# A change to a kernel

A Trainium2 kernel in raw Bass. Each change is traced through the code before it is run; then its result is given, and at the end why.

## The kernel

This version passes the check below. Parts that the changes do not touch are left out, as marked.

~~~python
from collections import namedtuple
from contextlib import ExitStack, contextmanager
import concourse.bass as bass
from concourse import mybir
F32, F16 = mybir.dt.float32, mybir.dt.float16
I32 = mybir.dt.int32
ALU = mybir.AluOpType
ACT = mybir.ActivationFunctionType
AX = mybir.AxisListType.X
P = 128
N = 3125
E = 100000
C = 96
NT = -(-N // P)
NP = NT * P
LAST = N - (NT - 1) * P
G = 5
NG = NT // G
# ... lines 19 to 21 left out
W = 16
NW = -(-N // W)
# ... lines 24 to 30 left out
CODES = NT * W
# ... lines 32 to 37 left out
QUAD = 4
# ... lines 39 to 44 left out
BY_ACT = (2, 4, 3)
LATER = 2
STATS_FIRST = 5
# ... lines 48 to 53 stand in the diff
    def value(self):
        return self.n if self.reg is None else self.reg * self.per + self.n
    def __call__(self, ins):
        ins.then_inc(self.sem, 1)
        self.n += 1
        self.eng.wait_ge(self.sem, self.value())
    def lag(self, ins):
        ins.then_inc(self.sem, 1)
        self.n += 1
        self.eng.wait_ge(self.sem, self.value() - 1)
    def later(self, ins):
        ins.then_inc(self.sem, 1)
        self.n += 1
    def all(self):
        self.eng.wait_ge(self.sem, self.value())
# ... lines 69 to 73 left out
def semaphores(nc, k, phase, names):
    held = namedtuple(phase, names)(*[nc.alloc_semaphore(f"{phase}_{n}") for n in names.split()])
# ... lines 76 to 81 left out
            yield c, inner.enter_context(nc.Block())
def flat(ap):
    return ap.rearrange("p a b -> p (a b)")
# ... lines 85 to 90 stand in the diff
        _, starts = nc.values_load_multi_w_load_instructions(
            k.start_i[0:1, some[0]:some[-1] + 1], engines=[engine], min_val=0, max_val=STEP * EP * NS,
            skip_runtime_bounds_check_because="a start is STEP times a count of at most EP * NS samples")
        for w, start in zip(some, starts):
            i = w - FIRST[load]
            eng.dma_start(keys[2 * i:2 * i + 2, load % 2, :], d.keys[:, bass.ds(start, WE)]).then_inc(landed, 16)
def build_adjacency(nc, k, d, c):
    def sb(name, shape, dt):
        return c.enter_context(nc.sbuf_tensor(name, shape, dt))
    def sem(name):
        k.held.append(nc.alloc_semaphore(name))
        return k.held[-1]
# ... lines 103 to 106 left out
    rows_iota = sb("rows_iota", [P, P], F16)
    codes_iota = sb("codes_iota", [P, CODES + 2], F16)
    bound = sb("bound", [P, NW], F16)
    hot_row = sb("hot_row", [P, 2, QUAD * WT, P], F16)
    hot_code = sb("hot_code", [P, 2, QUAD * sum(WIDE)], F16)
    negative = sb("negative", [P, 2, MOST], F32)
    distance = sb("distance", [P, 2, QUAD, WIDE[-1]], F16)
# ... lines 114 to 119 stand in the diff
    missed = k.start_i[0:1, 0:1]
    def early(t, dt, n):
        return k.ADJ[0:EP, t, 0:2 * n].bitcast(dt)
    dst, src, row_i, tile_i = (early(t, I32, EF) for t in range(4))
    dst_scaled, row_f, code_f = (early(t, F32, EF) for t in range(4, 7))
    below = [k.ADJ[0:EP, 7 + s, 0:NS // SLICES * NW] for s in range(SLICES)]
    pads = k.ADJ[0:1, 7 + SLICES, 0:4 * (LEAD + WE)].bitcast(F32).rearrange("p (e n) -> p e n", e=2)
    counts = c.enter_context(nc.psum_tensor("counts", [P, 2 * HELD, 512], F32))
    keys_ps = c.enter_context(nc.psum_tensor("keys_ps", [P, 512], F32))
    degree_ps = c.enter_context(nc.psum_tensor("degree_ps", [P, 512], F32))
    count_ps, total_ps = degree_ps[0:1, 0:NW], keys_ps[0:1, 0:NT]
    dst_in, src_in, x_in, keys_out = sem("dst_in"), sem("src_in"), sem("x_in"), sem("keys_out")
    pads_ready, x_pad, iotas, idents = sem("pads_ready"), sem("x_pad"), sem("iotas"), sem("idents")
    scaled_ready, rows_ready, rows_f_ready, codes_ready = (
        sem("scaled_ready"), sem("rows_ready"), sem("rows_f_ready"), sem("codes_ready"))
    below_ready, count_ready, starts_ready = sem("below_ready"), sem("count_ready"), sem("starts_ready")
    window_in = [sem(f"window_in{n}") for n in range(len(LOADS))]
    keys_turned, keys_unpacked = sem("keys_turned"), sem("keys_unpacked")
    hot_ready, counted, stored = sem("hot_ready"), sem("counted"), sem("stored")
    distance_ready, act_hot_ready = sem("distance_ready"), sem("act_hot_ready")
# ... lines 140 to 145 stand in the diff
        sem("g_keys_in"), sem("g_hot_ready"), sem("g_counted"), sem("g_window_done"), sem("g_stored"), sem("g_degree_ready"))
    block = c.enter_context(nc.Block())
    at_code = [QUAD * sum(WIDE[:b]) for b in range(WT + 1)]
# ... lines 149 to 164 left out
    def _(sp):
# ... lines 166 to 171 left out
        for g in range(NG):
            full = min((g + 1) * G, NT - 1)
            sp.dma_start(k.X[:, g * G:full, :], d.x[g * G * P:full * P, :].rearrange("(t p) f -> p t f", p=P)).then_inc(x_in, 16)
        sp.dma_start(k.X[0:LAST, NT - 1, :], d.x[(NT - 1) * P:N, :]).then_inc(x_in, 16)
# ... lines 176 to 194 left out
    def _(pool):
        chain = Chain(pool, pool_chain)
# ... lines 197 to 201 left out
        pool.iota(own[:, :], pattern=[[CODES // 2 * QUAD, MOST // QUAD], [0, WT], [CODES // 2, QUAD]], base=0,
# ... lines 203 to 205 left out
        chain(pool.iota(codes_iota[:, :], pattern=[[1, CODES + 2]], base=0, channel_multiplier=0,
                        allow_small_or_imprecise_dtypes=True))
        pool.tensor_scalar(codes_iota[:, :], codes_iota[:, :], HALF, None, ALU.mult).then_inc(iotas, 1)
# ... lines 209 to 214 stand in the diff
        chain = Chain(dve, dve_chain)
        dve.memset(pads[:, 0, :], -1.0).then_inc(pads_ready, 1)
        dve.memset(pads[:, 1, 0:LEAD], -1.0).then_inc(pads_ready, 1)
        dve.memset(pads[:, 1, LEAD:], HALF * NT * (N + P)).then_inc(pads_ready, 1)
        dve.memset(k.X[:, NT - 1, :], 0.0).then_inc(x_pad, 1)
        chain(dve.memset(k.ones_h[:, :], 1.0))
        chain(dve.memset(k.ones[:, :], 1.0))
# ... lines 222 to 259 left out
        def hot(load, q):
# ... lines 261 to 268 left out
            for b in range(WT - 1):
                at = first + b * QUAD
# ... lines 271 to 283 left out
        chain.later(dve.tensor_tensor(k.mean0[:, :], half_mean[0], half_mean[1], ALU.add))
        chain.later(dve.tensor_tensor(part_sum[:, :], half_mean[0], half_mean[1], ALU.subtract))
        chain(dve.tensor_tensor(k.var0[:, :], half_sum[0], half_sum[1], ALU.add))
        chain.later(dve.tensor_scalar(k.mean0[:, :], k.mean0[:, :], 0.5, None, ALU.mult))
        chain(nc.vector.scalar_tensor_tensor(out=part_sum[:, :], in0=part_sum[:, :], scalar=C / 4, in1=part_sum[:, :],
# ... lines 289 to 302 stand in the diff
        chain(dve.tensor_reduce(total[:, :], total_ps, axis=AX, op=ALU.add))
# ... lines 304 to 309 stand in the diff
            dve.sem_inc(g_counted, 2)
            dve.wait_ge(g_keys_in, 32)
            chain(dve.tensor_copy(g_row, g_row_f))
            chain(dve.tensor_scalar(g_code, g_code, HALF * CODES, None, ALU.add))
            with dve.Fori(0, NW) as w:
# ... lines 315 to 318 left out
                with dve.Fori(0, batches // 2) as r:
                    for b in range(2):
                        dve.wait_ge(g_counted, w * batches + r * 2 + (b + 1))
                        dve.tensor_tensor(g_hot_row[b], rows_iota[0:EP, :].unsqueeze(1).to_broadcast([EP, WT, P]),
                                          g_row[:, bass.ds(r * 2 * WT + b * WT, WT)].unsqueeze(2).to_broadcast([EP, WT, P]),
                                          ALU.is_equal)
                        chain.all()
                        for j in range(WT):
                            last = dve.tensor_scalar(g_hot_code[b][:, j, :], codes_iota[0:EP, 0:CODES],
                                                     g_code[:, bass.ds(r * 2 * WT + (b * WT + j), 1)], None, ALU.is_equal)
# ... lines 329 to 339 stand in the diff
        def keep_busy(times):
            for _ in range(times):
                nc.tensor.matmul(keys_ps[:, 0:NW], bound[:, 0:P], bound[:, :], start=True, stop=True)
# ... lines 343 to 376 left out
            last.then_inc(counted, 1)
        def degree(p):
# ... lines 379 to 385 stand in the diff
        turn(1)
        for load in range(len(LOADS)):
# ... lines 388 to 397 left out
        pe.wait_ge(out_deg_ready, 1)
        nc.tensor.matmul(total_ps, k.ones[:, 0:1], k.out_deg[:, :], start=True, stop=True).then_inc(total_ready, 1)
        pe.wait_ge(flag_ready, 1)
        again = pe.value_load(missed, min_val=0, max_val=1)
        with pe.If(again):
# ... lines 403 to 405 left out
            with pe.Fori(0, NW) as w:
                pe.wait_ge(g_stored, w + 1)
                clear(counts[:, 0, 0:CODES])
                with pe.Fori(0, batches // 2) as r:
                    for b in range(2):
                        pe.wait_ge(g_hot_ready, w * batches + r * 2 + (b + 1))
                        for j in range(WT):
                            last = nc.tensor.matmul(counts[:, 0, 0:CODES], g_hot_row[b][:, j, :], g_hot_code[b][:, j, :],
                                                    start=False, stop=False)
# ... lines 415 to 421 stand in the diff
    def _(act):
        for part, array in zip((src[0:EVEN, :], src[EVEN:EP, :]), pieces(d.src)):
            act.dma_start(part, array).then_inc(src_in, 16)
        act.preload_act_table(ACT.Copy)
        act.wait_ge(dst_in, 32)
        nc.scalar.activation(dst_scaled, dst, ACT.Copy, scale=HALF * NT).then_inc(scaled_ready, 1)
        act.wait_ge(rows_ready, 1)
        nc.scalar.activation(row_f, row_i, ACT.Copy).then_inc(rows_f_ready, 1)
# ... lines 430 to 443 left out
        def distances(load, q):
# ... lines 445 to 447 left out
            for w in range(QUAD):
                at = (q - quads(load)[0]) * QUAD + w
                nc.scalar.activation(distance[:, q % 2, w, :], codes_iota[:, FROM[-1]:CODES], ACT.Abs,
                                     bias=negative[:, load % 2, at:at + 1]).then_inc(distance_ready, 1)
# ... lines 452 to 462 left out
        for p in range(PAIRS):
# ... lines 464 to 468 left out
            nc.scalar.activation(k.ADJ[:, :, 2 * p * W:2 * (p + 1) * W].rearrange("p t (b o) -> p t b o", o=W),
                                 counts_of(2 * (p % HELD), 2), ACT.Copy, scale=UNIT).then_inc(stored, 1)
        act.preload_act_table(ACT.Sqrt)
        act.wait_ge(clipped, 1)
        nc.scalar.activation(k.roots[:, :, :], k.clipped[:, :, :], ACT.Sqrt).then_inc(rooted, 1)
# ... lines 474 to 476 left out
        with act.If(again):
            act.sem_inc(g_stored, 1)
            with act.Fori(0, NW) as w:
                act.wait_ge(g_window_done, w + 1)
                nc.scalar.activation(k.ADJ[:, :, bass.ds(w * W, W)].unsqueeze(2),
                                     counts_of(0, 1), ACT.Copy, scale=UNIT).then_inc(g_stored, 1)
            act.wait_ge(g_stored, NW + 1)
            act.wait_ge(g_clipped, 1)
            nc.scalar.activation(k.roots[:, :, :], k.clipped[:, :, :], ACT.Sqrt).then_inc(g_rooted, 1)
PARTS = 2
SCALE = 2048.0
ONE = PARTS * C
YC = ONE + 2
CHUNK = 4
CW = CHUNK * P
BC = C + 1
BIG = 3.0e38
BN_EPS = GN_EPS = 1e-5
def tiles(ap, g, n=G):
    return ap[:, g * n:(g + 1) * n, :] if isinstance(g, int) else ap[:, bass.ds(g * n, n), :]
def group(ap, g):
    return ap[:, g * G:(g + 1) * G]
def across(ap):
    return ap.unsqueeze(2).to_broadcast([P, ap.shape[1], C])
def down(ap, n=NT):
# ... lines 502 to 508 stand in the diff
    for g in range(NG):
        pe.wait_ge(y_ready, g + 1)
        for j in range(G):
            if g == 0 and drained is not None:
                pe.wait_ge(drained, NT - G + j + 1)
            for i in range(g * G, (g + 1) * G):
                last = product(j, i)
            if g == NG - 1:
# ... lines 517 to 529 stand in the diff
    nc.scalar.activation(part(y, 0, g), tiles(k.H, g), ACT.Copy, scale=SCALE).then_inc(high, 1)
def dve_low(nc, k, dve, g, high, y_ready, y):
    dve.wait_ge(high, g + 1)
    nc.vector.scalar_tensor_tensor(out=part(y, 1, g), in0=tiles(k.H, g), scalar=SCALE, in1=part(y, 0, g), op0=ALU.mult,
                                   op1=ALU.subtract).then_inc(y_ready, 1)
def row_statistics(nc, k, dve, s, j):
# ... lines 536 to 538 left out
    dve.bn_stats(k.row_stats[:, j % 2, :], k.X[:, j, :]).then_inc(s.row_measured, 1)
# ... lines 540 to 542 left out
def row_variance(nc, k, dve, s, g):
    dve.wait_ge(s.row_moments, G * (g + 1))
    dve.tensor_scalar(group(k.row_dev, g), tiles(k.moments, g)[:, :, 1], LN_EPS, None, ALU.add).then_inc(s.variance, 1)
def row_scales(nc, k, dve, s, g):
    dve.wait_ge(s.deviation, g + 1)
    dve.reciprocal(group(k.row_scale, g), group(k.row_dev, g)).then_inc(s.row_scale, 1)
    dve.wait_ge(s.row_scale, g + 1)
    nc.vector.scalar_tensor_tensor(out=group(k.row_shift, g), in0=tiles(k.moments, g)[:, :, 0], scalar=-1.0,
                                   in1=group(k.row_scale, g), op0=ALU.mult, op1=ALU.mult).then_inc(s.row_shift, 1)
def act_row_deviation(nc, k, act, s, g):
    act.wait_ge(s.variance, g + 1)
    nc.scalar.activation(group(k.row_dev, g), group(k.row_dev, g), ACT.Sqrt).then_inc(s.deviation, 1)
# ... lines 555 to 565 left out
def turned_at(t, n=1):
    at = (NT - G + t) * P % (BANKS * 512)
# ... lines 568 to 575 left out
        last = nc.tensor.transpose(flat(k.ps[0:C, :, :])[:, a:z], k.H[:, t, :], k.ident[:, :])
        if t % CHUNK == CHUNK - 1 or t == NT - 1:
            last.then_inc(tiles_turned, 1)
def measure(nc, k, dve, tiles_turned, measured, n):
    nodes = min(CHUNK * P, N - n * CHUNK * P)
    at = turned_at(n * CHUNK)[0]
    dve.wait_ge(tiles_turned, n + 1)
    dve.bn_stats(k.column_stats[:, n, :], flat(k.ps[0:C, :, :])[:, at:at + nodes]).then_inc(measured, 1)
# ... lines 584 to 586 left out
def convolutions(nc, k, d, c, block):
    s = semaphores(nc, k, "c1", "chain vectors columns centred value high "
                   "y_ready summed emptied in_clipped in_root factor h_ready tiles_turned measured var_h dev_h affine gated back")
    u = semaphores(nc, k, "c2", "value high y_ready summed emptied added biased next_high next_y " + ROW_NAMES)
    w = semaphores(nc, k, "weights", "loads turned copied")
# ... lines 592 to 597 left out
    turned, logits = k.ps[0:C, 3, 256:256 + 2 * C], k.ps[0:C, 3, 256 + 2 * C:260 + 2 * C]
    k.weights_copied = w.copied
    k.att_weights = c.enter_context(nc.sbuf_tensor("att_weights", [C, C + 2], F32))[:, :], k.att_weights_2
    k.y_ready, k.drained, k.normal_rows = u.next_y, u.emptied, u.normal
# ... lines 602 to 612 left out
        sp.wait_ge(s.vectors, 2 * 16)
        sp.wait_ge(s.columns, 2 * 16)
        sp.wait_ge(w.loads, 6 * 16)
# ... lines 616 to 634 stand in the diff
        def degrees(n, first, end):
            dve.wait_ge(s.emptied, 2 * end)
            chain(dve.tensor_scalar(k.in_deg[:, first:end], k.in_deg[:, first:end], 1.0, None, ALU.max))
            dve.reciprocal(k.inv_deg[:, first:end], k.in_deg[:, first:end]).then_inc(s.in_clipped, 1)
        def finish(n, first, end):
            dve.wait_ge(s.in_root, n + 1)
            chain(dve.reciprocal(k.in_norm[:, first:end], k.in_norm[:, first:end]))
            dve.tensor_scalar(k.in_norm[:, first:end], k.in_norm[:, first:end], 1 / (SCALE * UNIT), None, ALU.mult).then_inc(s.factor, 1)
# ... lines 643 to 648 left out
        for j in range(NT):
# ... lines 650 to 652 left out
            add_parts(nc, k, tiles(k.H, j, 1), j % G).then_inc(s.emptied, 1)
            nc.vector.tensor_copy(k.in_deg[:, j:j + 1], k.ps[:, j % G, ONE:ONE + 1]).then_inc(s.emptied, 1)
# ... lines 655 to 670 left out
        dve.wait_ge(w.turned, 4)
        for n in range(2):
            dve.tensor_copy(k.att_weights[n][:, 0:C], turned[:, n * C:(n + 1) * C]).then_inc(w.copied, 1)
            dve.tensor_copy(k.att_weights[n][:, C:C + 2], logits[:, 2 * n:2 * n + 2]).then_inc(w.copied, 1)
# ... lines 675 to 678 left out
        for g in range(NG):
            dve.wait_ge(s.back, g + 1)
            dve.tensor_tensor(tiles(k.H, g), back(g), across(group(k.out_norm, g)), ALU.mult).then_inc(u.value, 1)
# ... lines 682 to 684 left out
        dve.tensor_tensor(k.X[:, :, :], k.X[:, :, :], down(bias2), ALU.add).then_inc(u.biased, 1)
        dve.wait_ge(u.biased, 1)
        def update(j):
            dve.wait_ge(u.emptied, j + 1)
            nc.vector.scalar_tensor_tensor(out=k.X[:, j, :], in0=k.H[:, j, :], scalar=k.in_norm[:, j:j + 1], in1=k.X[:, j, :],
                                           op0=ALU.mult, op1=ALU.add).then_inc(u.added, 1)
        for j in range(NT + 6):
            if j < NT:
                dve.wait_ge(u.summed, j + 1)
                add_parts(nc, k, tiles(k.H, j, 1), j % G).then_inc(u.emptied, 1)
# ... lines 695 to 704 left out
            if (j - 6) % G == G - 1 and 0 <= j - 6 < NT - G:
                dve_low(nc, k, dve, (j - 6) // G, u.next_high, u.next_y, k.Y2)
        dve_low(nc, k, dve, NG - 1, u.next_high, u.next_y, k.Y2)
# ... lines 708 to 714 stand in the diff
            nc.scalar.activation(k.in_norm[:, first:end], k.in_deg[:, first:end], ACT.Sqrt).then_inc(s.in_root, 1)
        act.wait_ge(s.var_h, 1)
        nc.scalar.activation(dev, var, ACT.Sqrt).then_inc(s.dev_h, 1)
# ... lines 718 to 728 left out
        for g in range(NG):
            if g + 2 < NG:
                gate(g + 2)
            act.wait_ge(u.value, g + 1)
# ... lines 733 to 740 left out
    def _(pe):
        def turn(j):
            for at, first, end in BN_TURN_AT:
                if j == at:
                    if end > CHUNK * 3:
                        pe.wait_ge(s.emptied, 2 * (NT - G + (end - CHUNK * 3) // CHUNK))
# ... lines 747 to 752 left out
        pe.wait_ge(s.emptied, 2 * NT)
        for n in range(2):
            nc.tensor.transpose(turned[:, n * C:(n + 1) * C], w_in[:, n, :], k.ident[0:C, 0:C]).then_inc(w.turned, 1)
            nc.tensor.matmul(logits[:, 2 * n:2 * n + 2], w_in[:, n, :], a_in[:, n, :], start=True, stop=True).then_inc(w.turned, 1)
        pe.wait_ge(s.h_ready, NT)
        turn_tiles(nc, k, pe, s.tiles_turned, NT - 1, NT)
        for g in range(NG):
            pe.wait_ge(s.gated, g + 1)
            if g >= 2:
                pe.wait_ge(u.value, g - 1)
# ... lines 763 to 765 left out
        pe.wait_ge(u.value, NG)
        pe.wait_ge(w.copied, 4)
        pe_aggregate(k, nc, pe, u, k.Y, u.y_ready, 1, ONE, lambda j: None)
def sage(nc, k, d, c, block):
    names = "high summed emptied agg_ready turned copied product added "
    s = semaphores(nc, k, "sg1", names + "chain inputs parts_ready total_ready bound bound_root weights relu biased")
    u = semaphores(nc, k, "sg2", names + "y_ready stored x_stored adj_stored " + ROW_NAMES)
    ends = [0]
    def work(rows, cols):
        ends.append(ends[-1] + cols)
        return k.work[0:rows, ends[-2]:ends[-1]]
    A = work(P, 3 * C).rearrange("p (a f) -> p a f", f=C)
    HT = work(C, 4 * P)
    w_squares, HT = HT[:, 0:2 * C], HT.rearrange("p (a q) -> p a q", a=2)
    w1, w2 = (work(C, 2 * C) for n in range(2))
    b1, b2 = (work(P, C) for n in range(2))
# ... lines 782 to 787 stand in the diff
        sp.dma_start(w1[:, C:2 * C], d.W_self1).then_inc(s.inputs, 16)
        sp.dma_start(b1_column[:, :], d.b1.rearrange("(f a) -> f a", a=1)).then_inc(s.inputs, 16)
        load_rows(sp, [(b1, d.b1), (b2, d.b2)], s.inputs)
        sp.dma_start(w2[:, 0:C], d.W_neigh2).then_inc(s.inputs, 16)
        sp.dma_start(w2[:, C:2 * C], d.W_self2).then_inc(s.inputs, 16)
        for g in range(NG):
            sp.dma_start(d.kept_adj[g * G * P:(g + 1) * G * P, :].rearrange("(t p) q -> p t q", p=P), tiles(k.ADJ, g)).then_inc(u.adj_stored, 16)
        for g in range(NG):
            sp.wait_ge(u.normal, G * (g + 1))
            sp.dma_start(tiles(d.residual, g), tiles(k.H, g)).then_inc(u.stored, 16)
            if g == NG - 2:
                sp.wait_ge(u.added, NT)
                sp.dma_start(d.kept_x, k.X).then_inc(u.x_stored, 16)
        sp.wait_ge(s.inputs, 7 * 16)
    @block.vector
    def _(dve):
        chain = Chain(dve, s.chain)
# ... lines 805 to 808 left out
        nc.vector.scalar_tensor_tensor(out=parts[:, 0:1], in0=parts[:, 0:1], scalar=2.0 * C, in1=parts[:, 1:2],
                                       op0=ALU.mult, op1=ALU.add).then_inc(s.parts_ready, 1)
        def weights():
            dve.wait_ge(s.total_ready, 1)
            dve.tensor_scalar(size[:, 0:1], k.ps[:, PRODUCT, 0:1], 2.0, 1e-30, ALU.mult, ALU.add).then_inc(s.bound, 1)
            dve.wait_ge(s.bound_root, 1)
            chain(dve.reciprocal(size[:, 2:3], size[:, 1:2]))
            chain(dve.tensor_scalar(b1[:, :], b1[:, :], size[:, 2:3], None, ALU.mult))
            dve.tensor_scalar(w1[:, :], w1[:, :], size[0:C, 2:3], None, ALU.mult).then_inc(s.weights, 1)
            dve.tensor_scalar(w2[:, :], w2[:, :], size[0:C, 1:2], None, ALU.mult).then_inc(s.weights, 1)
        def mean_of(j, v):
            out = A[:, j % 3, :]
            dve.wait_ge(v.summed, j + 1)
            if j >= 3:
                dve.wait_ge(v.turned, j - 2)
            add_parts(nc, k, A[:, j % 3:j % 3 + 1, :], j % G).then_inc(v.emptied, 1)
            dve.wait_ge(v.emptied, j + 1)
            dve.tensor_scalar(out, out, k.inv_deg[:, j:j + 1], 1 / (SCALE * UNIT), ALU.mult, ALU.mult).then_inc(v.agg_ready, 1)
# ... lines 827 to 837 stand in the diff
                g = j - BIASED_FROM
                if g == 0:
                    dve.wait_ge(k.normal_rows, NT)
                dve.tensor_tensor(tiles(k.X, g), tiles(k.X, g), down(b2[:, :], G), ALU.add).then_inc(s.biased, 1)
            if j >= 2 * G and j % G == 0:
                dve_low(nc, k, dve, j // G - 2, s.high, u.y_ready, k.Y)
        dve_low(nc, k, dve, NG - 1, s.high, u.y_ready, k.Y)
        dve.wait_ge(s.biased, NG)
        def output_2(j):
            dve.wait_ge(u.product, j + 1)
            dve.tensor_tensor(k.X[:, j, :], k.X[:, j, :], k.ps[:, PRODUCT + j % 2, 0:C], ALU.add).then_inc(u.added, 1)
# ... lines 849 to 862 left out
    def _(act):
        act.wait_ge(s.bound, 1)
        nc.scalar.activation(size[:, 1:2], size[:, 0:1], ACT.Sqrt).then_inc(s.bound_root, 1)
        def copy_turned(j, v):
# ... lines 867 to 873 stand in the diff
            act.wait_ge(s.relu, g + 1)
            act_high(nc, k, g, s.high, k.Y)
# ... lines 876 to 887 left out
        act_normalise_rows(nc, k, act, u, NG - 1)
    @block.tensor
# ... lines 890 to 899 stand in the diff
                pe.wait_ge(v.added, j - 1)
            bank = k.ps[:, PRODUCT + j % 2, 0:C]
            nc.tensor.matmul(bank, HT[:, j % 2, 0:P], w[:, 0:C], start=True, stop=False)
# ... lines 903 to 912 stand in the diff
                    pe.wait_ge(s.weights, 2)
# ... lines 914 to 922 stand in the diff
def load_destinations(k, d, sp, ch, done):
    sp.dma_start(k.spare[:, ch % 2 * G * P:(ch % 2 + 1) * G * P].rearrange("p (t q) -> p t q", q=P),
                 d.a_dst[ch * G:(ch + 1) * G, :].unsqueeze(0).to_broadcast([P, G, P])).then_inc(done, 16)
def prepare_attention(nc, k, d, c, block, name, layer):
    first = layer == 0
    s = semaphores(nc, k, name, "chain turned copied leaked product emptied_d emptied_a exp_ready t_ready high_ready low_ready "
                   "sized ad_turned ad_copied ad_stored row_0 row_1 extremes ex_turned ex_diag ex_rows")
    weights = k.att_weights[layer]
# ... lines 931 to 934 left out
    HT = [k.spare[0:C, a * G * P:(a + 1) * G * P] for a in range(2)]
# ... lines 936 to 948 left out
    def _(sp):
        sp.wait_ge(s.ad_copied, 1)
        sp.dma_start(d.a_dst, HT[0][0:NT, 0:P]).then_inc(s.ad_stored, 16)
# ... lines 952 to 957 left out
    def _(dve):
        chain = Chain(dve, s.chain)
        def evict(g):
            dve.wait_ge(s.product, g + 1)
            dve.tensor_copy(group(k.a_d, g), products(g)[:, :, C + 1])
            dve.tensor_copy(group(k.a_s, g), products(g)[:, :, C]).then_inc(s.emptied_d, 1)
        def scaled(g):
# ... lines 965 to 968 left out
            if g == 0 and first:
                dve.wait_ge(s.turned, 2)
# ... lines 971 to 975 left out
        def low(g):
            for a in range(2):
                dve.wait_ge(s.high_ready, 2 * g + a + 1)
                into = tiles(features[a], g)
                nc.vector.scalar_tensor_tensor(out=into[:, :, BC:2 * BC], in0=scratch[a], scalar=FEATURE_SCALE, in1=into[:, :, 0:BC],
                                               op0=ALU.mult, op1=ALU.subtract).then_inc(s.low_ready, 1)
# ... lines 982 to 989 left out
        def leaky(g):
            dve.wait_ge(s.copied, g + 1)
# ... lines 992 to 1021 left out
        dve.tensor_scalar(ext[0:4, 5:9], k.ident[0:4, 0:4], ext[0:4, 4:5], None, ALU.mult).then_inc(s.ex_diag, 1)
# ... lines 1023 to 1029 left out
    def _(act):
        if first:
            act.preload_act_table(ACT.Exp)
        def factor(g):
            act.wait_ge(s.emptied_d, g + 1)
            for a, scale in ((0, 1.0), (1, SLOPE)):
                nc.scalar.activation(group(factors[a], g), group(k.a_s, g), ACT.Exp, scale=scale).then_inc(s.exp_ready, 1)
        def empty(g):
            act.wait_ge(s.product, g + 1)
            nc.scalar.activation(tiles(k.Hg, g)[:, :, 0:C], products(g)[:, :, 0:C], ACT.Copy).then_inc(s.emptied_a, 1)
        def high(g):
            if g == 0 and first:
                act.wait_ge(k.x_stored, 16)
            for a in range(2):
                act.wait_ge(s.t_ready, 2 * g + a + 1)
                nc.scalar.activation(tiles(features[a], g)[:, :, 0:BC], scratch[a], ACT.Copy, scale=FEATURE_SCALE).then_inc(s.high_ready, 1)
# ... lines 1046 to 1077 left out
    def _(pe):
# ... lines 1079 to 1085 left out
        def multiply(g):
# ... lines 1087 to 1090 left out
            for t in range(G):
                last = nc.tensor.matmul(k.ps[:, 4 + g % 2, t * (C + 2):(t + 1) * (C + 2)], HT[g % len(HT)][:, t * P:(t + 1) * P],
                                        weights, start=True, stop=True)
# ... lines 1094 to 1115 left out
BANKS, FIRST_BANK = 8, 4
# ... lines 1117 to 1121 left out
MASK = G * P // 2
SLOT = MOST_TILES * MASK
# ... lines 1124 to 1132 left out
def turn_chunk(k, d, sp, m, first=0, end=NG):
# ... lines 1134 to 1136 left out
def attend(nc, k, d, name, b, last=False, passed=()):
    with ExitStack() as c:
# ... lines 1139 to 1151 left out
        def cols(ch, n):
# ... lines 1153 to 1291 left out
        parts = dead[:, 2 * SLOT:2 * SLOT + G * 2 * BC].rearrange("p (t f) -> p t f", f=2 * BC)
# ... lines 1293 to 1316 left out
        def step_of(x):
            at = (x - (end_of(unit_at[x]) - units[unit_at[x]][2])) * MASK
# ... lines 1319 to 1509 left out
        chain = Chain(dve, s.chain)
# ... lines 1511 to 1514 left out
        chain.later(nc.vector.scalar_tensor_tensor(out=offset, in0=mean, scalar=unit, in1=less, op0=ALU.mult, op1=ALU.add))
# ... lines 1516 to 1530 left out
def last_norm(nc, k, d, c, block):
    s = semaphores(nc, k, "last", "scaled raised lifted bent added measured row_moments variance deviation row_scale row_factor row_shift "
                   "normal high y_ready unscaled summed emptied final stored")
    R = k.R
    held = flat(k.H[:, :, :])
    turned = [held[0:C, g * G * P:(g + 1) * G * P] for g in range(3)] + [k.spare[0:C, g * G * P:(g + 1) * G * P] for g in range(2)]
# ... lines 1537 to 1544 left out
    def _(dve):
# ... lines 1546 to 1568 left out
        def scales(g):
# ... lines 1570 to 1572 left out
            dve.tensor_tensor(group(k.row_scale, g), group(k.row_dev, g), group(k.dis, g), ALU.mult).then_inc(s.row_scale, 1)
            dve.wait_ge(s.row_scale, g + 1)
            nc.vector.scalar_tensor_tensor(out=group(k.row_shift, g), in0=tiles(k.moments, g)[:, :, 0], scalar=-1.0,
                                           in1=group(k.row_scale, g), op0=ALU.mult, op1=ALU.mult).then_inc(s.row_shift, 1)
        def low(g):
            dve.wait_ge(s.high, g + 1)
            nc.vector.scalar_tensor_tensor(out=part(k.Y, 1, g), in0=tiles(R, g), scalar=SCALE, in1=part(k.Y, 0, g), op0=ALU.mult,
                                           op1=ALU.subtract).then_inc(s.y_ready, 1)
# ... lines 1581 to 1598 left out
        dve.tensor_scalar(k.inv_deg[:, :], k.dis[:, :], 1 / (SCALE * UNIT), None, ALU.mult).then_inc(s.unscaled, 1)
        dve.wait_ge(s.unscaled, 1)
        def final(j):
            dve.wait_ge(s.emptied, j + 1)
            nc.vector.scalar_tensor_tensor(out=k.X[:, j, :], in0=k.H[:, j, :], scalar=k.inv_deg[:, j:j + 1], in1=k.X[:, j, :],
                                           op0=ALU.mult, op1=ALU.add).then_inc(s.final, 1)
        for j in range(NT):
            dve.wait_ge(s.summed, j // 2 + 1)
            nc.vector.tensor_reduce(tiles(k.H, j, 1), sums(j).rearrange("p (q f) -> p f q", q=PARTS), axis=AX,
                                    op=ALU.add).then_inc(s.emptied, 1)
# ... lines 1609 to 1612 left out
    def _(act):
# ... lines 1614 to 1618 left out
        def rows(g):
# ... lines 1620 to 1624 left out
            nc.scalar.activation(part(k.Y, 0, g), tiles(R, g), ACT.Copy, scale=SCALE).then_inc(s.high, 1)
# ... lines 1626 to 1632 left out
    def _(pe):
# ... lines 1634 to 1643 left out
        def product(j, i):
            a, m = j // G, i // G
            at = m * G * P + j % G * P
            return nc.tensor.matmul(sums(j), k.ADJ[:, a * G + i % G, at:at + P], k.Y[:, i, 0:ONE],
                                    start=i == 0 and j % 2 == 0, stop=i == NT - 1 and (j % 2 == 1 or j == NT - 1))
        def over_chunk(m, first, end):
            pe.wait_ge(k.adj_turned[m], NG * 16)
            pe.wait_ge(s.y_ready, m + 1)
# ... lines 1652 to 1672 left out
        for j in range(2 * AT_ONCE, NT):
            if j % 2 == 0:
                pe.wait_ge(s.emptied, j - 2 * AT_ONCE + 2)
# ... lines 1676 to 1680 left out
    def _(sp):
        turn_chunk(k, d, sp, NG - 2, HELD_BACK)
        turn_chunk(k, d, sp, NG - 1)
        for first, end in zip((0, *ENDS), ENDS):
            sp.wait_ge(s.final, end)
            if end < NT:
                sp.dma_start(d.out[first * P:end * P, :].rearrange("(t p) f -> p t f", p=P), k.X[:, first:end, :]).then_inc(s.stored, 16)
        sp.dma_start(d.out[(NT - 1) * P:N, :], k.X[0:LAST, NT - 1, :]).then_inc(s.stored, 16)
# ... lines 1689 to 1691 left out
def network(nc, d):
    with ExitStack() as c:
        def sb(name, shape, dt):
            return c.enter_context(nc.sbuf_tensor(name, shape, dt))
        k = OnChip()
        k.held = []
        k.ADJ = sb("adjacency", [P, NT, NP], F16)
        x_memory = sb("x_sb", [P, NT * BC], F32)
        k.X = x_memory[:, 0:NT * C].rearrange("p (t f) -> p t f", f=C)
        k.G1 = x_memory[:, :].bitcast(F16).rearrange("p (t f) -> p t f", f=2 * BC)
        k.ident, k.ident_h, k.loops_h = sb("ident", [P, P], F32), sb("ident_h", [P, P], F16), sb("loops_h", [P, P], F16)
        k.ones, k.ones_h = sb("ones", [P, P], F32), sb("ones_h", [P, 2], F16)
# ... lines 1704 to 1713 stand in the diff
        k.x_memory = x_memory
        y32 = sb("y_sb", [P, NT * (C + 2) + 2 * G * P + 2 * C], F32)[:, :]
        k.Y = y32[:, 0:NT * YC // 2].bitcast(F16).rearrange("p (t f) -> p t f", f=YC)
# ... lines 1717 to 1725 left out
        k.Y2 = k.loose[:, 0:NT * ONE // 2].bitcast(F16).rearrange("p (t f) -> p t f", f=ONE)
# ... lines 1727 to 1735 left out
        k.ps = c.enter_context(nc.psum_tensor("banks", [P, 8, 512], F32))
# ... lines 1737 to 1783 left out
~~~

## The check

Each version is built for the chip and then run in the instruction-level simulator with its race detector on. The run must end, and the outputs must be finite and agree with the reference within bounds. A version can fail by a data race, a semaphore race, a deadlock, NaN or inf, wrong values, a read of memory that it has not written, or a refusal by the build. The simulator fills memory that was never written with NaN and refuses most reads of bytes that still belong to an earlier tile. The race detector takes semaphore waits and drains, with what follows from them, as order. Queue order serves between TensorE's matmuls and transposes, except in the row-tile case below; on another engine it does not order a compute instruction's write after an earlier compute instruction's read, whatever the distance. It also counts as data races, when nothing orders them, two engines on one PSUM bank and 32-partition quadrant, reads included; two matmuls from different row tiles of one tiling mode into one bank and quadrant; and two Pool instructions in which different Q7 cores both read or both write the same 16 partitions, the cores being counted from each operand's start partition. A wait on an engine's compute instruction covers its earlier compute instructions. Most reads of SBUF or PSUM bytes last written under another tensor's name are refused, padding included.

## Change 1, to the kernel above

~~~diff
--- before.py
+++ after.py
@@ -48,6 +48,7 @@
 BUSY_FIRST, BUSY_NEXT = 60, 45
 UNIT = 0.25
 LN_EPS = 1e-5
+CENTRED = 3
 class Chain:
     def __init__(self, eng, sem):
         self.eng, self.sem, self.n, self.reg, self.per = eng, sem, 0, None, 0
@@ -85,6 +86,12 @@
 def pieces(array):
     return (array[0:EVEN * EF].rearrange("(p f) -> p f", p=EVEN),
             array[EVEN * EF:E].rearrange("(p f) -> p f", p=EP - EVEN))
+def centre_rows(nc, k, dve, g, centred):
+    return dve.tensor_tensor(tiles(k.H, g), tiles(k.X, g), across(group(k.mean0, g)), ALU.subtract).then_inc(centred, 1)
+def value_rows(nc, k, dve, g, value):
+    return nc.vector.scalar_tensor_tensor(out=tiles(k.H, g), in0=tiles(k.H, g), scalar=0.0,
+                                          in1=across(group(k.roots[:, 1, :], g)),
+                                          op0=ALU.max, op1=ALU.mult).then_inc(value, 1)
 def load_windows(nc, k, d, eng, engine, load, keys, windows, landed):
     for at in range(0, len(windows), ADDRESSES):
         some = windows[at:at + ADDRESSES]
@@ -114,6 +121,7 @@
     node_stats = sb("node_stats", [P, NT, 6], F32)
     part_sum = sb("part_sum", [P, NT], F32)
     zeros = sb("zeros", [P, P], F16)
+    per_edge = sb("per_edge", [P, P], F16)
     sample_i = sb("sample_i", [P, NS], I32)
     sample = sb("sample", [P, NS, 2], F16)
     total = sb("total", [1, 1], F32)
@@ -140,6 +148,7 @@
     stats_ready = sem("stats_ready")
     degree_ready, out_deg_ready, total_ready, flag_ready = (
         sem("degree_ready"), sem("out_deg_ready"), sem("total_ready"), sem("flag_ready"))
+    centred, valued, g_centred = sem("centred"), sem("valued"), sem("g_centred")
     clipped, rooted, g_clipped, g_rooted = sem("clipped"), sem("rooted"), sem("g_clipped"), sem("g_rooted")
     dve_chain, pool_chain = sem("dve_chain1"), sem("pool_chain1")
     g_keys_in, g_hot_ready, g_counted, g_window_done, g_stored, g_degree_ready = (
@@ -209,6 +218,7 @@
         pool.wait_ge(idents, 1)
         pool.tensor_copy(k.ident_h[:, :], k.ident[:, :]).then_inc(idents, 1)
         pool.tensor_scalar(k.loops_h[:, :], k.ident[:, :], UNIT, None, ALU.mult)
+        pool.tensor_scalar(per_edge[:, :], k.ident[:, :], 1 / UNIT, None, ALU.mult)
         pool.memset(zeros[:, :], 0.0).then_inc(idents, 1)
     @block.vector
     def _(dve):
@@ -289,14 +299,15 @@
                                              op0=ALU.mult, op1=ALU.mult))
         chain(dve.tensor_tensor(k.var0[:, :], k.var0[:, :], part_sum[:, :], ALU.add))
         chain(dve.tensor_scalar(k.var0[:, :], k.var0[:, :], 1.0 / C, LN_EPS, ALU.mult, ALU.add))
+        for g in range(CENTRED):
+            centre_rows(nc, k, dve, g, centred)
         def degrees():
-            chain(dve.tensor_reduce(k.out_deg[:, :], degree_ps[:, 0:CODES].rearrange("p (t w) -> p t w", w=W), axis=AX, op=ALU.add))
+            return dve.tensor_reduce(k.out_deg[:, :], degree_ps[:, 0:CODES].rearrange("p (t w) -> p t w", w=W), axis=AX, op=ALU.add)
         def products_of_norms(done):
             chain(dve.tensor_scalar(k.clipped[:, 0, :], k.out_deg[:, :], 1.0, None, ALU.max))
             dve.tensor_tensor(k.clipped[:, 1, :], k.clipped[:, 0, :], k.var0[:, :], ALU.mult).then_inc(done, 1)
         dve.wait_ge(degree_ready, 1)
-        degrees()
-        dve.tensor_scalar(k.out_deg[:, :], k.out_deg[:, :], 1 / UNIT, None, ALU.mult).then_inc(out_deg_ready, 1)
+        degrees().then_inc(out_deg_ready, 1)
         dve.wait_ge(out_deg_ready, 1)
         products_of_norms(clipped)
         dve.wait_ge(total_ready, 1)
@@ -304,6 +315,8 @@
         dve.tensor_scalar(missed, total[:, :], float(E), None, ALU.is_lt).then_inc(flag_ready, 1)
         dve.wait_ge(rooted, 1)
         chain(dve.reciprocal(k.roots[:, :, :], k.roots[:, :, :]))
+        dve.wait_ge(centred, 1)
+        value_rows(nc, k, dve, 0, valued)
         dve.wait_ge(flag_ready, 1)
         again = dve.value_load(missed, min_val=0, max_val=1)
         with dve.If(again):
@@ -329,11 +342,15 @@
                         last.then_inc(g_hot_ready, 1)
             chain.end(NW)
             dve.wait_ge(g_degree_ready, 1)
-            degrees()
-            chain(dve.tensor_scalar(k.out_deg[:, :], k.out_deg[:, :], 1 / UNIT, None, ALU.mult))
+            chain(degrees())
             products_of_norms(g_clipped)
+            dve.wait_ge(valued, 1)
+            centre_rows(nc, k, dve, 0, g_centred)
             dve.wait_ge(g_rooted, 1)
             chain(dve.reciprocal(k.roots[:, :, :], k.roots[:, :, :]))
+            dve.wait_ge(g_centred, 1)
+            value_rows(nc, k, dve, 0, valued)
+            dve.wait_ge(valued, 2)
     @block.tensor
     def _(pe):
         n = NS // SLICES
@@ -379,7 +396,7 @@
             pe.wait_ge(stored, p + 1)
             for i in range(2):
                 at = (2 * p + i) * W
-                last = nc.tensor.matmul(degree_ps[:, 0:CODES], k.ident_h[:, :], k.ADJ[:, :, at:at + W],
+                last = nc.tensor.matmul(degree_ps[:, 0:CODES], per_edge[:, :], k.ADJ[:, :, at:at + W],
                                         start=p == 0 and i == 0, stop=p == PAIRS - 1 and i == 1)
             return last
         turn(0)
@@ -415,7 +432,7 @@
                         last.then_inc(g_counted, 1)
                 clear(counts[:, 0, 0:CODES], stop=True).then_inc(g_window_done, 1)
                 pe.wait_ge(g_stored, w + 2)
-                nc.tensor.matmul(degree_ps[:, 0:CODES], k.ident_h[:, :], k.ADJ[:, :, bass.ds(w * W, W)], start=False,
+                nc.tensor.matmul(degree_ps[:, 0:CODES], per_edge[:, :], k.ADJ[:, :, bass.ds(w * W, W)], start=False,
                                  stop=False)
             clear(degree_ps[:, 0:CODES], stop=True).then_inc(g_degree_ready, 1)
     @block.scalar
@@ -502,7 +519,7 @@
     return ap.unsqueeze(1).to_broadcast([P, n, C])
 def part(y, q, g):
     return tiles(y, g)[:, :, q * C:(q + 1) * C]
-def pe_aggregate(k, nc, pe, s, y, y_ready, reads, cols, after, drained=None, between=None):
+def pe_aggregate(k, nc, pe, s, y, y_ready, reads, cols, after, drained=None, between=None, delayed=False):
     def product(j, i):
         return nc.tensor.matmul(k.ps[:, j % G, 0:cols], k.ADJ[:, i, j * P:(j + 1) * P], y[:, i, 0:cols],
                                 start=i == 0, stop=i == NT - 1)
@@ -517,13 +534,16 @@
                 last.then_inc(s.summed, 1)
         if between is not None:
             between(g)
-    for j in range(NT):
+    for j in range(G if delayed else 0, NT):
+        lag = delayed and j < 2 * G - 1
         if j >= G:
             pe.wait_ge(s.emptied, (j + 1 - G) * reads)
             for i in range(NT):
+                if lag and i == NT // 2:
+                    after(2 * (j - G) + 1)
                 last = product(j, i)
             last.then_inc(s.summed, 1)
-        after(j)
+        after(2 * (j - G) + 2 if lag else j)
 def add_parts(nc, k, out, b):
     return nc.vector.tensor_reduce(out, k.ps[:, b, 0:ONE].rearrange("p (q f) -> p f q", q=PARTS), axis=AX, op=ALU.add)
 def act_high(nc, k, g, high, y):
@@ -616,19 +636,13 @@
     @block.vector
     def _(dve):
         chain = Chain(dve, s.chain)
-        def centre(g):
-            dve.tensor_tensor(tiles(k.H, g), tiles(k.X, g), across(group(k.mean0, g)), ALU.subtract).then_inc(s.centred, 1)
-        def value(g):
-            dve.wait_ge(s.centred, g + 1)
-            nc.vector.scalar_tensor_tensor(out=tiles(k.H, g), in0=tiles(k.H, g), scalar=0.0,
-                                           in1=across(group(k.roots[:, 1, :], g)),
-                                           op0=ALU.max, op1=ALU.mult).then_inc(s.value, 1)
-        centre(0)
         chain(dve.memset(k.Y[:, :, ONE:YC], 1 / UNIT))
         for g in range(NG):
-            value(g)
             if g + 1 < NG:
-                centre(g + 1)
+                if g + 1 >= CENTRED:
+                    centre_rows(nc, k, dve, g + 1, s.centred)
+                    dve.wait_ge(s.centred, g + 2 - CENTRED)
+                value_rows(nc, k, dve, g + 1, s.value)
             dve_low(nc, k, dve, g, s.high, s.y_ready, k.Y)
         chain(nc.vector.scalar_tensor_tensor(out=k.dis[:, :], in0=k.out_deg[:, :], scalar=1.0, in1=k.out_norm,
                                              op0=ALU.min, op1=ALU.mult))
@@ -708,7 +722,8 @@
     @block.scalar
     def _(act):
         for g in range(NG):
-            act.wait_ge(s.value, g + 1)
+            if g:
+                act.wait_ge(s.value, g)
             act_high(nc, k, g, s.high, k.Y)
         for n, (first, end) in enumerate(zip((0, *FINISHED), FINISHED)):
             act.wait_ge(s.in_clipped, n + 1)
@@ -782,6 +797,8 @@
     b1_column, parts, size = work(C, 1), work(C, 2), work(P, 4)
     k.residual_stored, k.x_stored, k.adj_stored, k.h_ready = u.stored, u.x_stored, u.adj_stored, u.normal
     TURNED, PRODUCT = 5, 6
+    def turned(j):
+        return k.ps[0:C, TURNED, j % 2 * 2 * P:(j % 2 + 1) * 2 * P]
     @block.sync
     def _(sp):
         sp.dma_start(w1[:, 0:C], d.W_neigh1).then_inc(s.inputs, 16)
@@ -827,11 +844,10 @@
         def output_1(j):
             dve.wait_ge(s.product, j + 1)
             dve.tensor_tensor(k.H[:, j, :], k.ps[:, PRODUCT + j % 2, 0:C], b1[:, :], ALU.add).then_inc(s.added, 1)
+        weights()
         for j in range(NT + 2):
             if j < NT:
                 mean_of(j, s)
-            if j == 0:
-                weights()
             if j >= 2:
                 output_1(j - 2)
             if BIASED_FROM <= j < BIASED_FROM + NG:
@@ -867,7 +883,7 @@
             act.wait_ge(v.turned, j + 1)
             if j >= 2:
                 act.wait_ge(v.product, j - 1)
-            nc.scalar.activation(HT[:, j % 2, :], k.ps[0:C, TURNED, 0:2 * P], ACT.Copy).then_inc(v.copied, 1)
+            nc.scalar.activation(HT[:, j % 2, :], turned(j), ACT.Copy).then_inc(v.copied, 1)
         def relu(g):
             act.wait_ge(s.added, G * (g + 1))
             nc.scalar.activation(tiles(k.H, g), tiles(k.H, g), ACT.Relu).then_inc(s.relu, 1)
@@ -890,10 +906,10 @@
     def _(pe):
         def turn(j, v):
             pe.wait_ge(v.agg_ready, j + 1)
-            if j >= 1:
-                pe.wait_ge(v.copied, j)
-            nc.tensor.transpose(k.ps[0:C, TURNED, 0:P], A[:, j % 3, :], k.ident[:, :])
-            nc.tensor.transpose(k.ps[0:C, TURNED, P:2 * P], k.H[:, j, :], k.ident[:, :]).then_inc(v.turned, 1)
+            if j >= 2:
+                pe.wait_ge(v.copied, j - 1)
+            nc.tensor.transpose(turned(j)[:, 0:P], A[:, j % 3, :], k.ident[:, :])
+            nc.tensor.transpose(turned(j)[:, P:2 * P], k.H[:, j, :], k.ident[:, :]).then_inc(v.turned, 1)
         def multiply(j, v, w):
             pe.wait_ge(v.copied, j + 1)
             if j >= 2:
@@ -903,10 +919,6 @@
             nc.tensor.matmul(bank, HT[:, j % 2, P:2 * P], w[:, C:2 * C], start=False, stop=True).then_inc(v.product, 1)
         def step(v, w):
             def after(j):
-                if j == 0 and v is s:
-                    pe.wait_ge(s.parts_ready, 1)
-                    nc.tensor.matmul(k.ps[:, PRODUCT, 0:1], k.ones[0:C, :], parts[:, 0:1], start=True,
-                                     stop=True).then_inc(s.total_ready, 1)
                 if 1 <= j <= NT:
                     turn(j - 1, v)
                 if j == 2 and v is s:
@@ -914,9 +926,14 @@
                 if j >= 2:
                     multiply(j - 2, v, w)
             return after
+        def bound(g):
+            if g == NG - 2:
+                pe.wait_ge(s.parts_ready, 1)
+                nc.tensor.matmul(k.ps[:, PRODUCT, 0:1], k.ones[0:C, :], parts[:, 0:1], start=True,
+                                 stop=True).then_inc(s.total_ready, 1)
         first, second = step(s, w1), step(u, w2)
-        pe_aggregate(k, nc, pe, s, k.Y2, k.y_ready, 1, ONE, first, k.drained)
-        pe_aggregate(k, nc, pe, u, k.Y, u.y_ready, 1, ONE, second, s.emptied, lambda g: first(NT + g) if g < 2 else None)
+        pe_aggregate(k, nc, pe, s, k.Y2, k.y_ready, 1, ONE, first, k.drained, bound, True)
+        pe_aggregate(k, nc, pe, u, k.Y, u.y_ready, 1, ONE, second, s.emptied, lambda g: first(NT + g) if g < 2 else None, True)
         second(NT)
         second(NT + 1)
 BIASED_FROM = 6
@@ -1704,10 +1721,10 @@
         k.out_deg, k.mean0, k.var0 = (sb(n, [P, NT], F32) for n in ("out_deg", "mean0", "var0"))
         k.clipped, k.roots = sb("clipped", [P, 2, NT], F32), sb("roots", [P, 2, NT], F32)
         k.out_norm = k.roots[:, 0, :]
+        k.H = sb("h_sb", [P, NT, C], F32)
         with ExitStack() as c2:
             build_adjacency(nc, k, d, c2)
         built, k.held = k.held, []
-        k.H = sb("h_sb", [P, NT, C], F32)
         k.loose = sb("loose", [P, NT * BC], F32)
         k.R = k.loose[:, 0:NT * C].rearrange("p (t f) -> p t f", f=C)
         k.G2 = k.loose[:, :].bitcast(F16).rearrange("p (t f) -> p t f", f=2 * BC)
~~~

### Trace

1. The hunks, in order.
   - `CENTRED = 3`; new helpers `centre_rows` (writes k.H from k.X and k.mean0) and `value_rows` (k.H in place, reading k.roots).
   - Build phase: new tensor `per_edge` [128,128] F16, and semaphores `centred`, `valued`, `g_centred`.
   - Pool writes `per_edge` = 4 × ident before `zeros`.
   - DVE centres groups 0 to 2, drops the ×1/UNIT on out_deg, and values group 0; the `again` path repeats that for group 0.
   - PE degree matmuls take `per_edge` instead of `ident_h`.
   - `pe_aggregate` gains `delayed`, which moves the `after` calls.
   - Convolutions: group 0 arrives done, and s.value and s.centred counts shift.
   - Sage: `turned(j)` alternates two halves of bank 5, `weights()` moves ahead of the loop, the wait on `copied` loosens by one, and the total matmul moves into `bound`.
   - k.H is allocated before build_adjacency.

2. Space. k.H is 25·96·4 = 9600 bytes per partition, now alive beside the build's temporaries; `per_edge` adds 256. The sizes that decide the total (WT, WIDE, MOST and unprinted tensors) are left out, so the sum cannot be formed. Nothing printed shows an overflow.

3. `per_edge`: written before the first read? Pool runs `loops_h`, `per_edge`, then `pool.memset(zeros[:, :], 0.0).then_inc(idents, 1)`. A wait on that increment covers the earlier Pool writes. PE's wait on `idents` is in lines left out. Pool's operands start at partition 0 and are SBUF F16 or F32, so each core keeps its own partitions. Value: ADJ holds count × 0.25, and a diagonal of 4 gives the count, which makes the removed ×4 redundant in both degree paths.

4. Build's DVE order. Does `centre_rows` see a finished mean0? The halving of mean0 uses `chain.later`, which raises the same count; the next `chain(...)` waits for the full count, so mean0 is done. X feeds the statistics of all tiles, so it has landed by then. `degrees().then_inc(out_deg_ready, 1)` is followed by DVE's own wait of 1, and PE waits 1 too. `value_rows(0)` follows the chained reciprocal and `dve.wait_ge(centred, 1)`. This closes.

5. `again` path: does ACT overwrite roots while `value_rows(0)` reads them? ACT waits `g_clipped` ≥ 1, which DVE raises later in its own queue, and that wait covers the earlier read. H is rewritten after `valued` ≥ 1, then `g_centred` ≥ 1, and the last wait is `valued` ≥ 2. Counts agree.

6. Without `again`, nothing in the build waits for `valued` = 1, yet ACT's `act_high` of group 0 now has no wait. Does the block's end order them? H is finished inside `block = c.enter_context(nc.Block())`, which closes with `c2`; the next phase reuses the memory of that stack. The exit's own code is not printed, so this rests on the block's exit and is kept as a lesser doubt.

7. Convolution counts. g=0: `value_rows(1)` makes s.value 1, and ACT at g=1 waits 1. g=2: `centre_rows(3)` makes s.centred 1, wait 2+2−3 = 1. g=3: group 4, wait 2, value 4; ACT at g=4 waits 4. g=4 computes no new group. All match.

8. `delayed` arithmetic. j=5 calls after(1) at i=12 and after(2) at the end; j=6 gives 3, 4; j=7 gives 5, 6; j=8 gives 7, 8; j=9 gives 9; j=24 gives 24. None is skipped: after(0) has nothing left to do. The first pass's 25 and 26 come through `first(NT + g)`, and the second's through `second(NT)`, `second(NT + 1)`. The inserted work targets banks 5, 6 and 7 while the open group sits in banks 0 to 4, so no `first_mm` clears an open sum.

9. Deadlock through `weights()` first? DVE waits `total_ready`, which PE raises in `bound(3)` after `parts_ready`; DVE raises that just before `weights()`. PE's earlier waits, `y_ready` up to 4 and `drained`, come from DVE's convolution part. Then ACT answers `bound` with `bound_root`. DVE next meets mean_of(0), and PE waits emptied ≥ 1 at j=5. No cycle. Bank 6, column 0: multiply(0) overwrites it only after copied ≥ 1, and ACT copies only after waiting `s.bound`, which is DVE's read. This closes.

10. The double-buffered transpose. The new lines are `return k.ps[0:C, TURNED, j % 2 * 2 * P:(j % 2 + 1) * 2 * P]` and
   `if j >= 2:` / `pe.wait_ge(v.copied, j - 1)`.
   turned(0) is bank 5, columns 0 to 255; turned(1) is bank 5, columns 256 to 511. A bank is 512 FP32 words, so both halves share one bank. Partitions 0 to 95 are quadrants 0, 1 and 2 for both.
   By columns, nothing overlaps: turn(2) rewrites half 0 after copied ≥ 1, which is copy 0. By bank, does anything hold PE's turn(j) until ACT's copy of j−1 is done?

11. First trip. after(1) runs turn(0), turned = 1. ACT's copy_turned(0) waits turned ≥ 1 and reads bank 5. On PE, after(2) runs turn(1) before multiply(0); turn(1) waits only agg_ready ≥ 2. That comes from mean_of(1) on DVE, which waits summed ≥ 2 and its own emptied; at j=1 it has neither a `turned` wait nor an output_1 before it. No wait in that path passes through ACT's copy 0. The `copied` ≥ 1 wait is in multiply(0), after turn(1). So PE's write into bank 5 and ACT's read of bank 5 are unordered.

12. Middle trip, j=10. turn(10) waits copied ≥ 9, so copies 0 to 8 are done, and agg_ready ≥ 11. DVE's mean_of(10) waits summed ≥ 11 and turned ≥ 8; the output_1(7) before it waits product ≥ 8. Multiply(8), earlier on PE, waited copied ≥ 9. Copy 9, released by turned ≥ 10, has no edge to turn(10). Last trip, turn(24): copied ≥ 23 leaves copy 23 free in the same way. The removed line, `pe.wait_ge(v.copied, j)`, supplied exactly that edge. The second pass repeats the pattern.

13. Does disjointness of columns excuse it? The Trainium skill's PSUM page says a TensorE write against a ScalarE read on one bank and 32-partition quadrant raises a collision even at disjoint columns, and that guarding must be by bank and quadrant. The check counts the same pair as a data race. PRODUCT by contrast alternates banks 6 and 7.

14. Weighing. The bank-5 pair in step 11 is unordered on every pass and for almost every tile, and no printed line closes it. The unseen space total and the block-exit question of step 6 are only possible faults. The forecast is a data race, as a PSUM bank conflict between PE's transpose j and ACT's copy of j−1.

Verdict before the run: it fails with a data race (chance of passing: 4 in 100).

### Result

The version failed with a data race.

~~~text
PsumBankConflict: PSUM bank conflict (core 0): Activation READ(banks) and the earlier PE WRITE(banks) both use PSUM bank 5, partitions 0-31, and nothing orders them: the earlier instruction is PE instruction #3401 and engine Activation is only synchronized with PE instructions through #3386.
Prior Instruction I-8025 :  PE Matmult out=[dt.float32@banks_set+2944:[[4096, 96], [1, 128]]] in=[dt.float32@ident_set:[[128, 128], [1, 128]], dt.float32@h_sb_set+96:[[2400, 128], [1, 96]]] start_tensor_calc=True stop_tensor_calc=True is_transpose=True tile_size=(128, 128) tile_position=(0, 0)  update:S[sg1_turned]++1
Current Instruction I-7650 : ACT Activation wait:S[sg1_turned]>=1 out=[dt.float32@y_sb_set+2713:[[3922, 96], [1, 256]]] in=[dt.float32@banks_set+2560:[[4096, 96], [1, 256]], 0, 1, 0] func=ActivationFunctionType.Copy  update:S[sg1_copied]++1
~~~

## Trying a fix

Step 11 found this: PE #3401, I-8025, is the second transpose of turn(1); I-7650 is ACT's copy 0, in bank 5, synchronized only through #3386. The repair needs copy j-1 before turn(j); banks 0 to 4, 6 and 7 are taken, so the try restores the wait on `copied`.

~~~diff
--- before.py
+++ after.py
@@ -907,6 +907,6 @@
         def turn(j, v):
             pe.wait_ge(v.agg_ready, j + 1)
-            if j >= 2:
-                pe.wait_ge(v.copied, j - 1)
+            if j >= 1:
+                pe.wait_ge(v.copied, j)
             nc.tensor.transpose(turned(j)[:, 0:P], A[:, j % 3, :], k.ident[:, :])
             nc.tensor.transpose(turned(j)[:, P:2 * P], k.H[:, j, :], k.ident[:, :]).then_inc(v.turned, 1)
~~~

turn(j) now starts after copies 0 to j-1, in both passes, so bank 5 has one user at a time. No cycle arises: copy j-1 needs turn(j-1) and `product` up to j-2, both earlier on PE, and `bound` is served before. The alternating halves stay and `copied` counts are unchanged. A fault hidden behind this one, in the new `delayed` order or a later phase, is the remaining risk; the counts traced for it close. Chance of passing: 88 in 100.

The patched version passed the check.

The run confirms that the restored wait cures the fault, in both passes, as `turn` serves both; nothing was run on a chip. The try's claim that no cycle arises also rested on ScalarE's left-out loop; the pass bears it out for this check. The order is what sharing bank 5 needs. It gives up the overlap of transpose j with copy j-1, so the alternating halves of `turned(j)` stay but no longer buy that overlap. No other printed place needs mending. The `delayed` order and the other hunks passed together, and none was tested alone.

## Why change 1 failed

The deciding rule, stated by the check and the Trainium skill's PSUM page, is exclusion by bank and quadrant, not by column. Before the change, `pe.wait_ge(v.copied, j)` kept PE out of bank 5 until the previous copy was done. That page measures a TensorE write against a ScalarE read at disjoint columns as a collision with mostly wrong reads, so a chip would be harmed too whenever the two overlap in time (not run).

The trace in hindsight. The forecast was right. Steps 10, 11 and 13 decided it and hold, and the message names the pair of step 11. Recounted: step 12's `copied` ≥ 9 covers copies 0 to 8 and leaves copy 9 free, and step 8's calls run 1 to 24 without a gap. The patched version keeps everything but the loosened wait, so its pass settles step 2's space total and step 6's block-exit doubt, for this check only. Steps 3 and 4 leaned on left-out waits for `idents` and X; the last trip in step 12 and the second pass depend on ScalarE's left-out loop and were not reported. The run of the patched version showed no second fault.

To carry over. When a PSUM buffer is split in two and a wait is loosened by one trip, check whether both halves share a bank and quadrant; accesses there by two different engines must be ordered even when their columns are disjoint, here TensorE's write and ScalarE's read.
